# A change to a kernel

A Trainium2 kernel in raw Bass. Each change is traced through the code before it is run; then its result is given, and at the end why.

## The inputs

From the reference program:

~~~python
kernel_name = 'mk_hybrid_d2_jaxref_r8_d91d5f'
~~~

The reference program's inputs, by name, type and shape:

~~~text
L0_attn_a_x: float32 [32, 256, 128]
L0_attn_a_Wq: float32 [128, 128]
L0_attn_a_bq: float32 [128]
L0_attn_a_Wk: float32 [128, 128]
L0_attn_a_bk: float32 [128]
L0_attn_a_Wv: float32 [128, 128]
L0_attn_a_bv: float32 [128]
L0_attn_a_rel_emb: float32 [16, 511]
L0_attn_b_qkv_w: float32 [384, 128]
L0_attn_b_qkv_b: float32 [384]
L0_attn_b_out_w: float32 [128, 128]
L0_attn_b_out_b: float32 [128]
L0_ffn_Wg: float32 [8, 128]
L0_ffn_ln_scale: float32 [8, 128]
L0_ffn_ln_bias: float32 [8, 128]
L0_ffn_W1: float32 [8, 128, 32]
L0_ffn_b1: float32 [8, 32]
L0_ffn_W2: float32 [8, 32, 128]
L0_ffn_b2: float32 [8, 128]
L1_attn_a_Wq: float32 [128, 128]
L1_attn_a_bq: float32 [128]
L1_attn_a_Wk: float32 [128, 128]
L1_attn_a_bk: float32 [128]
L1_attn_a_Wv: float32 [128, 128]
L1_attn_a_bv: float32 [128]
L1_attn_a_Wo: float32 [128, 128]
L1_attn_a_bo: float32 [128]
L1_attn_a_rel_emb: float32 [257, 8]
L1_attn_b_w_qkv: float32 [3072, 128]
L1_attn_b_w_out: float32 [128, 1024]
L1_ffn_w_shared_in: float32 [128, 256]
L1_ffn_w_shared_out: float32 [128, 128]
L1_ffn_w1_shared: float32 [128, 256]
L1_ffn_w2: float32 [8, 128, 128]
L1_ffn_w_gate: float32 [128, 8]
L1_ffn_gate_bias: float32 [8]
~~~

## The kernel

This version passes the check below. Parts that the changes do not touch are left out, as marked.

~~~python
import numpy as np
import concourse.bass as bass
from concourse import mybir
from contextlib import ExitStack
F32 = mybir.dt.float32
BF16 = mybir.dt.bfloat16
ALU = mybir.AluOpType
ACT = mybir.ActivationFunctionType
AX = mybir.AxisListType
P = 128
D = 128
SEQ = 256
TPB = SEQ // P
NH = 16
DH = D // NH
# ... lines 16 to 24 left out
def chain(engine, sem, base):
    done = [0]
    def step(instruction):
        done[0] += 1
        instruction.then_inc(sem, 1)
    def settle(but=0):
        engine.wait_ge(sem, base + (done[0] - but))
    return step, settle, lambda: done[0]
def core(nc, ctx, n_batches):
    tiles = TPB * n_batches
    sb = lambda name, shape: ctx.enter_context(nc.sbuf_tensor(name, shape, F32))
    return {
        "nc": nc, "batches": n_batches, "tiles": tiles,
        "x": sb("x_stream", [P, tiles + PAD, D]),
        "moments": sb("moments", [P, tiles + PAD, 2]),
# ... lines 40 to 43 left out
        "psum": ctx.enter_context(nc.psum_tensor("banks", [P, 8, 512], F32)),
    }
def load_steps(c, ctx, x_dram, ident_dram):
# ... lines 47 to 49 left out
    sem = nc.alloc_semaphore
    x_loaded = [sem(f"x_loaded{k}") for k in range(n_chunks)]
    ident_loaded, zeroed, stats_done, moments_done = sem("ident_loaded"), sem("zeroed"), sem("l_stats"), sem("l_mom")
    stats = ctx.enter_context(nc.sbuf_tensor("l_stats_sb", [P, 8, 6], F32))
# ... lines 54 to 60 left out
        nc.vector.memset(c["moments"][:, c["tiles"]:, :], 0.0).then_inc(zeroed, 1)
# ... lines 62 to 86 left out
def rstd_steps(c, tag, double):
    nc = c["nc"]
    chain_sem, root_in, root_out = (nc.alloc_semaphore(tag + n) for n in ("r_chain", "r_in", "r_out"))
# ... lines 90 to 94 left out
    def take_rstd(dve):
        step, settle, steps = chain(dve, chain_sem, 0)
# ... lines 97 to 107 left out
        nc.vector.tensor_scalar(shifted, c["moments"][:, :, 1], LN_EPS, None, ALU.add).then_inc(root_in, 1)
# ... lines 109 to 113 left out
            step(nc.vector.tensor_tensor(shifted, shifted, c["moments"][:, :, 1], ALU.mult))
# ... lines 115 to 121 left out
def store_stage(c, out_dram):
    nc = c["nc"]
    with nc.cleanup_on_exit(), ExitStack() as ctx:
        stored = nc.alloc_semaphore("stored")
# ... lines 126 to 134 left out
def later(n, by=1):
    return not isinstance(n, int) or n >= by
def each_pair(engine, count, unit):
    for u in range(2):
        unit(u, u)
    with engine.Fori(1, count // 2) as pair:
        for u in range(2):
            unit(pair * 2 + u, u)
# ... lines 143 to 145 left out
        ins = engine.tensor_scalar(xh[:, t, :], c["x"][:, tile, :].rearrange("p a d -> p (a d)"),
                                      c["moments"][:, tile, 0], scale[:, tile], ALU.subtract, ALU.mult)
    return ins
def normalise_by_pool(pool, nc, c, xh, n, scale, centred, tiles=TPB):
    here = bass.ds(n * tiles, tiles)
    wide = lambda t: t.rearrange("p (t o) -> p t o", o=1).broadcast_to([P, tiles, D])
# ... lines 152 to 154 left out
MEASURE_STEPS = 2
def updater(c, ctx, tag, tiles=TPB):
    nc = c["nc"]
    sb = lambda name, shape: ctx.enter_context(nc.sbuf_tensor(tag + name, shape, F32))
    fresh, stats, fresh_moments = sb("fresh", [P, tiles, D]), sb("stats", [P, tiles, 6]), sb("fresh_moments", [P, tiles, 2])
    summed, added, measured = (nc.alloc_semaphore(tag + n) for n in ("summed", "added", "measured"))
    def add(n, delta):
        nc.vector.tensor_tensor(fresh[:, :, :], c["x"][:, bass.ds(n * tiles, tiles), :], delta, ALU.add).then_inc(summed, 1)
    def measure(dve, n, step, settle, part):
        if part == 0:
            for t in range(tiles):
                ins = nc.vector.bn_stats(stats[:, t, :], fresh[:, t, :])
            step(ins)
        elif part == 1:
            settle()
            nc.vector.tensor_scalar(c["x"][:, bass.ds(n * tiles, tiles), :], fresh[:, :, :], 0.0, None, ALU.add).then_inc(added, 1)
            for t in range(tiles):
                ins = nc.vector.bn_aggr(fresh_moments[:, t, :], stats[:, t, :])
            step(ins)
        else:
            settle()
            nc.vector.tensor_scalar(c["moments"][:, bass.ds(n * tiles, tiles), :], fresh_moments[:, :, :], 0.0, None,
                                    ALU.add).then_inc(measured, 1)
            dve.wait_ge(measured, n + 1)
    def close(dve, n, step, settle, delta):
        add(n, delta)
        dve.wait_ge(summed, n + 1)
        for part in range(3):
            measure(dve, n, step, settle, part)
    return fresh, summed, added, add, measure, close
def attention_bias_stage(c, w, x_dram, ident_dram):
    nc = c["nc"]
    scale = -1.0 / float(np.sqrt(DH))
    DEPTH = 4
    with nc.cleanup_on_exit(), ExitStack() as ctx:
        sb = lambda name, shape, dt=F32: ctx.enter_context(nc.sbuf_tensor("a_" + name, shape, dt))
        sem = lambda n: nc.alloc_semaphore("a_" + n)
# ... lines 192 to 203 left out
        prob = sb("prob", [P, DEPTH, TPB, SEQ])
# ... lines 205 to 208 left out
        fresh, summed, added, add, measure, close = updater(c, ctx, "a_")
# ... lines 210 to 212 left out
        passed = sem("passed")
        weights, bias_in, preset, cleared, bias_neg, bq_ready = (
            sem(n) for n in ("weights", "bias_in", "preset", "cleared", "bias_neg", "bq_ready"))
        xh_done, xt_ps, xt_sb, qk_ps, v_ps, qk_sb, v_sb, parts_done, pool_chain = (
            sem(n) for n in ("xh_done", "xt_ps", "xt_sb", "qk_ps", "v_ps", "qk_sb", "v_sb", "parts_done", "pool_chain"))
        s_ready, m_done, e_done, t_done, ce_done, co_done, av_done, o_done, f_ps, f_done, dve_chain = (
# ... lines 219 to 248 left out
        def _(pool):
# ... lines 250 to 254 left out
            def split(n, u):
# ... lines 256 to 258 left out
                step, settle, steps = chain(pool, pool_chain, n * 2)
# ... lines 260 to 270 left out
        def _(act):
# ... lines 272 to 274 left out
            def copy_xt(n, u):
                act.wait_ge(xt_ps, n + 1)
                if later(n, 2):
                    act.wait_ge(v_ps, n - 1)
                nc.scalar.activation(xt[:, u], ps_xt, ACT.Copy).then_inc(xt_sb, 1)
# ... lines 280 to 294 left out
            def copy_pt(n, s):
# ... lines 296 to 299 left out
                nc.scalar.activation(pt[:, g % 2, j], ps_t[:, s % 2].rearrange("p (k q) -> p k q", k=TPB),
                                     ACT.Copy).then_inc(co_done, 1)
            def copy_out(n, g):
# ... lines 303 to 305 left out
                nc.scalar.activation(ot[:, g, :], ps_o[:, g % 2, (g // 2) * SEQ:(g // 2 + 1) * SEQ],
                                     ACT.Copy).then_inc(o_done, 1)
# ... lines 308 to 333 left out
        def _(dve):
# ... lines 335 to 348 left out
            def maxima(n, s):
# ... lines 350 to 353 left out
                dve.sem_inc(passed, 1)
# ... lines 355 to 366 left out
            def divide(n, step, settle):
# ... lines 368 to 371 left out
                nc.vector.tensor_tensor(att[:, :, :].rearrange("p t (h d) -> p (t h) d", d=DH), outs[:, :, 0:DH],
                                                rec[:, :].rearrange("p (a o) -> p a o", o=1).broadcast_to([P, TPB * NH, DH]), ALU.mult).then_inc(f_done, 1)
# ... lines 374 to 376 left out
            def batch(n, u):
                step, settle, steps = chain(dve, dve_chain, (n - 1) * 3)
                for s in range(NH):
# ... lines 380 to 389 left out
                    if s in (6, 7, 8) and later(n):
                        dve.wait_ge(summed, n)
# ... lines 392 to 397 left out
            dve.wait_ge(weights, 16 * 5)
# ... lines 399 to 401 left out
            for g in range(NG):
                group = bias[:, g * GH:(g + 1) * GH]
                nc.vector.tensor_scalar(group, group, -1.0, None, ALU.mult).then_inc(bias_neg, 1)
# ... lines 405 to 408 left out
            last = c["batches"] - 1
            step, settle, steps = chain(dve, dve_chain, last * 3)
# ... lines 411 to 413 left out
        def _(pe):
            def transpose_x(n):
                pe.wait_ge(xh_done, n + 1)
                if later(n):
                    pe.wait_ge(xt_sb, n)
                    pe.wait_ge(v_sb, n - 1 if later(n, 2) else n)
                if later(n, 3):
                    pe.wait_ge(f_done, n - 2)
                for t in range(TPB):
                    ins = nc.tensor.transpose(ps_xt[:, t * P:(t + 1) * P], xh[:, t, :], c["ident"][:, :])
                ins.then_inc(xt_ps, 1)
# ... lines 425 to 458 left out
            def values(n, u, g):
# ... lines 460 to 498 left out
            pe.wait_ge(weights, 16 * 5)
# ... lines 500 to 507 left out
            last = c["batches"] - 1
# ... lines 509 to 513 left out
def causal_attention_stage(c, w):
    nc = c["nc"]
    scale = -1.0 / float(np.sqrt(CH))
    VISIT, DEPTH = 4, 8
    VISITS = NH // VISIT
    with nc.cleanup_on_exit(), ExitStack() as ctx:
        sb = lambda name, shape, dt=F32: ctx.enter_context(nc.sbuf_tensor("c_" + name, shape, dt))
        sem = lambda n: nc.alloc_semaphore("c_" + n)
# ... lines 522 to 527 left out
        sc, prob = sb("sc", [P, DEPTH, P + SEQ]), sb("prob", [P, DEPTH, P + SEQ])
        nmax = sb("nmax", [P, DEPTH, TPB])
        total, share = sb("total", [P, DEPTH, TPB]), sb("share", [P, DEPTH, TPB])
        pt = sb("pt", [P, VISIT, P + SEQ])
        ot = sb("ot", [P, NC, SEQ])
        fresh, summed, added, add, measure, close = updater(c, ctx, "c_")
# ... lines 534 to 537 left out
        weights, dve_chain = (sem(n) for n in ("weights", "dve_chain"))
        xh_done, xt_ps, xt_sb, piece_ps, act_pieces, dve_pieces = (
            sem(n) for n in ("xh_done", "xt_ps", "xt_sb", "piece_ps", "act_pieces", "dve_pieces"))
        passed, passed_pool, s_ready, m_done, e_done, inverted, n_done, t_done, ce_done, co_done, av_done, o_done, y_ps = (
            sem(n) for n in ("passed", "passed_pool", "s_ready", "m_done", "e_done", "inverted", "n_done", "t_done", "ce_done",
# ... lines 543 to 551 left out
        def _(sp):
            for dst, src in ((wq, "wq"), (wk, "wk"), (wv, "wv"), (mask, "mask")):
                sp.dma_start(dst[:, :], w[src]).then_inc(weights, 16)
            sp.dma_start(wo[:, :, :], w["wo"]).then_inc(weights, 16)
        @block.gpsimd
        def _(pool):
            def divide(n, s):
                at = s % DEPTH
                pool.wait_ge(inverted, n * NH + s + 1)
                pool.sem_inc(passed_pool, 1)
# ... lines 562 to 581 left out
        def _(act):
            take_roots(act)
            def copy_xt(n):
                act.wait_ge(xt_ps, n + 1)
                if later(n):
                    act.wait_ge(piece_ps, NPIECE * n)
                nc.scalar.activation(xt[:, :], ps_xt, ACT.Copy).then_inc(xt_sb, 1)
            def piece(n, u, i):
# ... lines 590 to 594 left out
                copy_piece(lambda out, in_: nc.scalar.activation(out, in_, ACT.Copy), n, u, i).then_inc(act_pieces, 1)
# ... lines 596 to 604 left out
            def copy_pt(n, s):
# ... lines 606 to 608 left out
                nc.scalar.activation(pt[:, s % VISIT, :], ps_t[:, s % 2, 0:P + SEQ], ACT.Copy).then_inc(co_done, 1)
            def copy_out(n, v):
# ... lines 611 to 613 left out
                nc.scalar.activation(ot[:, 2 * v:2 * v + 2, :].rearrange("p c t -> p (c t)"), ps_o, ACT.Copy).then_inc(o_done, 1)
# ... lines 615 to 641 left out
        def _(dve):
# ... lines 643 to 654 left out
            def maxima(n, s):
# ... lines 656 to 659 left out
                dve.sem_inc(passed, 1)
# ... lines 661 to 666 left out
            def invert(n, s):
# ... lines 668 to 671 left out
                nc.vector.reciprocal(share[:, at, :], total[:, at, :]).then_inc(inverted, 1)
# ... lines 673 to 684 left out
            dve.wait_ge(weights, n_weights)
# ... lines 686 to 695 left out
            def batch(n, u):
                step, settle, steps = chain(dve, dve_chain, (n - 1) * 2)
                for v in range(VISITS):
# ... lines 699 to 715 left out
                    if v < 3 and later(n):
                        if v == 0:
                            dve.wait_ge(summed, n)
# ... lines 719 to 722 left out
            last = c["batches"] - 1
            step, settle, steps = chain(dve, dve_chain, last * 2)
            dve.wait_ge(summed, last + 1)
            for part in range(3):
                measure(dve, last, step, settle, part)
        @block.tensor
        def _(pe):
            def transpose_x(n):
                pe.wait_ge(xh_done, n + 1)
                if later(n):
                    pe.wait_ge(act_pieces, HALF * n)
                for t in range(TPB):
                    ins = nc.tensor.transpose(ps_xt[:, t * P:(t + 1) * P], xh[:, t, :], c["ident"][:, :])
                ins.then_inc(xt_ps, 1)
            def piece(n, i):
                if i == 0:
                    pe.wait_ge(xt_sb, n + 1)
                elif i >= 2:
# ... lines 741 to 751 left out
            def scores(n, u, v):
# ... lines 753 to 756 left out
                for pair in range(2):
                    pr = 2 * v + pair
                    for t, span in reversed(SPAN):
                        for j in range(2):
                            rows = slice(j * CH, (j + 1) * CH)
                            ins = nc.tensor.matmul(ps_s[:, 2 * pair + j, span], q[rows, u, pr, t * P:(t + 1) * P],
                                                   k[rows, u, pr, 0:(t + 1) * P], start=True, stop=True, tile_position=(j * CH, 0))
                ins.then_inc(s_ready, 1)
            def transpose_p(n, s):
# ... lines 766 to 768 left out
                for i in range(3):
                    ins = nc.tensor.transpose(ps_t[:, s % 2, i * P:(i + 1) * P], prob[:, s % DEPTH, i * P:(i + 1) * P], c["ident"][:, :])
                ins.then_inc(t_done, 1)
            def values(n, u, v):
# ... lines 773 to 781 left out
                for pair in range(2):
                    for t in range(TPB):
                        for j in range(2):
                            i = 2 * pair + j
                            head = VISIT * v + i
                            queries = slice(pair * SEQ, (pair + 1) * SEQ) if t == 0 else slice(pair * SEQ + P, (pair + 1) * SEQ)
# ... lines 788 to 799 left out
            pe.wait_ge(weights, n_weights)
# ... lines 801 to 808 left out
            def batch(n, u):
                for v in range(VISITS):
                    (far, fv), (near, nv) = visit_after(n, v, 2), visit_after(n, v, 1)
                    if v == 0 and later(n):
                        pe.wait_ge(summed, n)
                    scores(far, u if v < 2 else 1 - u, fv)
                    values(n, u, v)
                    for k, i in enumerate(AT_VISIT[v][:3]):
                        if k == 1:
                            pe.wait_ge(o_done, n * VISITS + v + 1)
                        piece(n + 1, i)
                    if v == 3:
                        transpose_x(n + 2)
                    transpose_p(near, VISIT * nv)
                    transpose_p(near, VISIT * nv + 1)
                    for i in AT_VISIT[v][3:]:
                        piece(n + 1, i)
                    if v == 3:
                        project_out(n)
                    transpose_p(near, VISIT * nv + 2)
                    transpose_p(near, VISIT * nv + 3)
            each_pair(pe, c["batches"], batch)
def gated_expert_stage(c, w, tag, out_dram=None):
    nc = c["nc"]
    blocks = c["tiles"] // BT
    H = w["shared_out"].shape[0]
    HALF = NE // 2
    with nc.cleanup_on_exit(), ExitStack() as ctx:
        sb = lambda name, shape, dt=F32: ctx.enter_context(nc.sbuf_tensor(tag + name, shape, dt))
        sem = lambda n: nc.alloc_semaphore(tag + n)
# ... lines 839 to 855 stand in the diff
        n_weights = 16 * 6
        GATE = 16
        take_roots, take_rstd = rstd_steps(c, tag, double=False)
        block = ctx.enter_context(nc.Block())
        @block.sync
        def _(sp):
            for dst, src in ((w_in, "in"), (w_so, "shared_out"), (w2, "w2"), (wg, "gate"), (gbias, "gbias"), (order, "order")):
                sp.dma_start(dst[tuple(slice(None) for _ in dst.shape)], w[src]).then_inc(weights, 16)
            if out_dram is not None:
                dst = out_dram.rearrange("b (t p) d -> p (b t) d", p=P)
                def store(n, u):
                    here = bass.ds(n * BT, BT)
                    sp.wait_ge(added, n + 1)
                    sp.dma_start(dst[:, here, :], c["x"][:, here, :]).then_inc(stored, 16)
                each_pair(sp, blocks, store)
                sp.wait_ge(stored, 16 * blocks)
        @block.tensor
        def _(pe):
            def transpose_x(n):
                pe.wait_ge(xh_done, n + 1)
                if later(n):
                    pe.wait_ge(logit_sb, n)
                for t in range(BT):
                    ins = nc.tensor.transpose(ps_xt[:, t * P:(t + 1) * P], xh[:, t, :], c["ident"][:, :])
                ins.then_inc(xt_ps, 1)
            def logits(n, u):
                pe.wait_ge(xt_sb, n + 1)
                for t in range(BT):
                    ins = nc.tensor.matmul(ps_logit[:, t, :], xt[:, u, t * P:(t + 1) * P], wg[:, :], start=True, stop=True)
                ins.then_inc(logit_ps, 1)
            def hidden(n, u, k):
                if k or later(n):
                    pe.wait_ge(hid_done, n * 2 + k)
                for ab in range(2):
                    ins = nc.tensor.matmul(ps_ab[:, ab], w_in[:, k, ab, :], xt[:, u], start=True, stop=True)
                ins.then_inc(ab_ps, 1)
            def shared(n, u):
                pe.wait_ge(hid_done, n * 2 + 1)
                if later(n):
                    pe.wait_ge(summed, n)
                for t in range(BT):
                    ins = nc.tensor.matmul(ps_so[:, t * P:(t + 1) * P], hid[:, u, 0, t * P:(t + 1) * P], w_so[:, :], start=True, stop=True)
                ins.then_inc(so_ps, 1)
            def routed(n, u, k):
                if k == 0:
                    pe.wait_ge(hid_done, n * 2 + 2)
                if k >= 2:
                    pe.wait_ge(r_used, n * 4 + k - 1)
                elif later(n):
                    pe.wait_ge(r_used, n * 4 + k - 1)
                for t in range(2):
                    tile, half = (k // 2) * 2 + t, k % 2
                    ins = nc.tensor.matmul(ps_r[:, (k % 2) * 2 + t], hid[:, u, 1, tile * P:(tile + 1) * P],
                                           w2[:, half * HALF:(half + 1) * HALF, :].rearrange("p e d -> p (e d)"), start=True, stop=True)
                ins.then_inc(r_ps, 1)
            pe.wait_ge(weights, n_weights)
            transpose_x(0)
# ... lines 913 to 927 stand in the diff
        @block.gpsimd
        def _(pool):
            def norm(n):
                if later(n):
                    pool.wait_ge(xt_ps, n)
                normalise_by_pool(pool, nc, c, xh, n, c["rstd"], centred, BT).then_inc(xh_done, 1)
            pool.wait_ge(rstd_done, 1)
            norm(0)
            norm(1)
            each_pair(pool, blocks, lambda n, u: norm(n + 2))
        @block.scalar
        def _(act):
            take_roots(act)
            def copy_xt(n, u):
                act.wait_ge(xt_ps, n + 1)
                if later(n, 2):
                    act.wait_ge(ab_ps, (n - 1) * 2)
                nc.scalar.activation(xt[:, u], ps_xt, ACT.Copy).then_inc(xt_sb, 1)
            def silu(n, k):
                act.wait_ge(ab_ps, n * 2 + k + 1)
# ... lines 948 to 1014 stand in the diff
                        else:
# ... lines 1016 to 1046 stand in the diff
EH = 32
NHALF = NE * EH // P
def pick_step(nc, i, picked, values, order, peak, cand):
    wide = lambda t: t.rearrange("p (a o) -> p a o", o=1).broadcast_to([P, BT, NE])
    if i == 0:
        return nc.vector.tensor_reduce(peak, values, AX.X, ALU.max)
    if i == 1:
        return nc.vector.tensor_tensor(cand, values, wide(peak), ALU.is_equal)
    if i == 2:
        return nc.vector.tensor_tensor(cand, cand, order, ALU.mult)
    if i == 3:
        return nc.vector.tensor_reduce(peak, cand, AX.X, ALU.max)
    return nc.vector.tensor_tensor(picked, cand, wide(peak), ALU.is_equal)
def expert_stage(c, w, tag):
    nc = c["nc"]
    blocks = c["tiles"] // BT
    with nc.cleanup_on_exit(), ExitStack() as ctx:
        sb = lambda name, shape, dt=F32: ctx.enter_context(nc.sbuf_tensor(tag + name, shape, dt))
        sem = lambda n: nc.alloc_semaphore(tag + n)
        w1, w1s, b1 = sb("w1", [P, NE, EH]), sb("w1s", [P, NE, EH]), sb("b1", [P, NHALF])
        lns, lnb, wg = (sb(n, [P, NE]) for n in ("lns", "lnb", "wg"))
        own = sb("own", [P, NHALF, NE])
        foldsum = sb("foldsum", [P, NHALF])
        folded = sb("folded", [P, NHALF, NE])
        w2, b2 = sb("w2", [P, NHALF, D]), sb("b2", [P, D])
        spread32, spread = sb("spread32", [NE, NHALF, P]), sb("spread", [P, NHALF, P], BF16)
        order = sb("order", [P, BT, NE])
        xh, xt = sb("xh", [P, BT, D]), sb("xt", [P, 2, BTOK])
        hid, masked = (sb(n, [P, 2, NHALF, BTOK]) for n in ("hid", "masked"))
        peak, cand, picked = sb("peak", [P, BT]), sb("cand", [P, BT, NE]), sb("picked", [P, BT, NE])
        pick32, pick16 = sb("pick32", [P, 2, BTOK]), sb("pick16", [P, 2, BTOK], BF16)
        fresh, summed, added, add, measure, close = updater(c, ctx, tag, BT)
        ps_xt, ps_h, ps_small, ps_pick, ps_mask, ps_y = (
            c["psum"][:, 0], c["psum"][:, 1:3], c["psum"][:, 3], c["psum"][:, 4], c["psum"][:, 5:7], c["psum"][:, 7])
        ps_logit = ps_small[:, 0:BT * NE].rearrange("p (t e) -> p t e", e=NE)
        ps_fold = ps_small[:, 64:64 + NHALF * NE].rearrange("p (t e) -> p t e", e=NE)
        weights, zeroed, rstd_done, centred, fold_ps, ready, w_chain, dve_chain = (
            sem(n) for n in ("weights", "zeroed", "rstd_done", "centred", "fold_ps", "ready", "w_chain", "dve_chain"))
        xh_done, xt_ps, xt_sb, h_ps, logit_ps, h_sb, picked_done, pick_ps, pick_sb, mask_ps, masked_done, y_ps = (
            sem(n) for n in ("xh_done", "xt_ps", "xt_sb", "h_ps", "logit_ps", "h_sb", "picked_done", "pick_ps", "pick_sb",
# ... lines 1087 to 1089 left out
        block = ctx.enter_context(nc.Block())
        @block.sync
        def _(sp):
            for dst, src in ((w1, "w1"), (b1, "b1"), (lns, "lns"), (lnb, "lnb"), (wg, "wg"), (own, "own"), (w2, "w2"),
                             (spread32, "spread"), (order, "order")):
                sp.dma_start(dst[tuple(slice(None) for _ in dst.shape)], w[src]).then_inc(weights, 16)
            sp.wait_ge(zeroed, 1)
            sp.dma_start(b2[0:NE, :], w["b2"]).then_inc(weights, 16)
        @block.tensor
        def _(pe):
            pe.wait_ge(weights, n_weights)
            for k in range(NHALF):
                ins = nc.tensor.matmul(ps_fold[:, k, :], w1[:, k * NE // NHALF:(k + 1) * NE // NHALF, :].rearrange("p e h -> p (e h)"),
# ... lines 1103 to 1105 left out
            def transpose_x(n):
                pe.wait_ge(xh_done, n + 1)
                if later(n):
                    pe.wait_ge(xt_sb, n)
                for t in range(BT):
                    ins = nc.tensor.transpose(ps_xt[:, t * P:(t + 1) * P], xh[:, t, :], c["ident"][:, :])
                ins.then_inc(xt_ps, 1)
            def products(n, u):
# ... lines 1114 to 1117 left out
                for t in range(BT):
                    ins = nc.tensor.matmul(ps_logit[:, t, :], xt[:, u, t * P:(t + 1) * P], wg[:, :], start=True, stop=True)
                ins.then_inc(logit_ps, 1)
                for k in range(NHALF):
                    ins = nc.tensor.matmul(ps_h[:, k], w1s[:, k * NE // NHALF:(k + 1) * NE // NHALF, :].rearrange("p e h -> p (e h)"),
                                           xt[:, u], start=True, stop=True)
                ins.then_inc(h_ps, 1)
            def pick(n):
# ... lines 1126 to 1128 left out
                for t in range(BT):
                    ins = nc.tensor.transpose(ps_pick[0:NE, t * P:(t + 1) * P], picked[:, t, :], c["ident"][:, :])
# ... lines 1131 to 1138 left out
            def back(n, u):
                pe.wait_ge(masked_done, n + 1)
                if later(n):
                    pe.wait_ge(summed, n)
                for t in range(BT):
# ... lines 1144 to 1148 left out
            def unit(n, u):
                products(n + 1, 1 - u)
                spread_picks(n, u)
                transpose_x(n + 2)
                if later(n):
                    back(n - 1, 1 - u)
                pick(n + 1)
# ... lines 1156 to 1159 left out
            each_pair(pe, blocks, unit)
            back(blocks - 1, (blocks - 1) % 2)
        @block.gpsimd
        def _(pool):
            def norm(n):
                if later(n):
                    pool.wait_ge(xt_ps, n)
                normalise_by_pool(pool, nc, c, xh, n, c["rstd2"], centred, BT).then_inc(xh_done, 1)
            pool.wait_ge(rstd_done, 1)
# ... lines 1169 to 1172 left out
        def _(act):
            take_roots(act)
            def copy_xt(n, u):
                act.wait_ge(xt_ps, n + 1)
                if later(n, 2):
                    act.wait_ge(h_ps, n - 1)
                nc.scalar.activation(xt[:, u], ps_xt, ACT.Copy).then_inc(xt_sb, 1)
            def ahead(n, u):
                act.wait_ge(h_ps, n + 1)
                if later(n, 2):
                    act.wait_ge(masked_done, n - 1)
                for k in range(NHALF):
                    ins = nc.scalar.activation(hid[:, u, k, :], ps_h[:, k], ACT.Gelu, bias=b1[:, k:k + 1])
                ins.then_inc(h_sb, 1)
                copy_xt(n + 1, 1 - u)
                act.wait_ge(pick_ps, n + 1)
                if later(n, 2):
                    act.wait_ge(y_ps, n - 1)
                nc.scalar.activation(pick16[0:NE, u, :], ps_pick[0:NE, :], ACT.Copy)
                nc.scalar.activation(pick32[0:NE, u, :], ps_pick[0:NE, :], ACT.Copy).then_inc(pick_sb, 1)
# ... lines 1193 to 1197 left out
        def _(dve):
# ... lines 1199 to 1203 left out
            dve.sem_inc(rstd_done, 1)
            w_step, w_settle, _ = chain(dve, w_chain, 0)
            dve.wait_ge(weights, n_weights)
# ... lines 1207 to 1216 left out
            def choose(n, step, settle):
                dve.wait_ge(logit_ps, n + 1)
# ... lines 1219 to 1237 left out
            def unit(n, u):
                step, settle, steps = chain(dve, dve_chain, n * 6)
                choose(n + 1, step, settle)
                mask(n, u)
                if later(n):
                    finish(n - 1, step, settle)
                else:
                    dve.sem_inc(dve_chain, MEASURE_STEPS)
                assert steps() == (6 if later(n) else 4)
            choose(0, w_step, w_settle)
            each_pair(dve, blocks, unit)
            step, settle, steps = chain(dve, dve_chain, blocks * 6)
# ... lines 1250 to 1252 left out
def linear_attention_stage(c, w):
# ... lines 1254 to 1256 left out
    with nc.cleanup_on_exit(), ExitStack() as ctx:
        sb = lambda name, shape, dt=F32: ctx.enter_context(nc.sbuf_tensor("b_" + name, shape, dt))
        sem = lambda n: nc.alloc_semaphore("b_" + n)
        wq, wk, wv, wo, bv, bk_row, bo = (sb(n, [P, D]) for n in ("wq", "wk", "wv", "wo", "bv", "bk_row", "bo"))
        bqk, own, causal = sb("bqk", [P, 2]), sb("own", [P, NH * VW]), sb("causal", [P, P])
        order, wq_by, wk_row_by = sb("order", [P, P]), sb("wq_by", [P, D]), sb("wk_row_by", [P, 2, D])
# ... lines 1263 to 1273 left out
        fresh, summed, added, add, measure, close = updater(c, ctx, "b_")
# ... lines 1275 to 1279 left out
        weights, preset, rstd_done, centred, dve_chain, measure_chain, passed, ordered, order_ps, placed = (
            sem(n) for n in ("weights", "preset", "rstd_done", "centred", "dve_chain", "measure_chain", "passed", "ordered",
                             "order_ps", "placed"))
        xh_done, xt_ps, xt_sb, qk_ps, v_ps, raw_done, qk_sb, v_sb, kn_sum, kn_done, kv_ps, kv_sb = (
            sem(n) for n in ("xh_done", "xt_ps", "xt_sb", "qk_ps", "v_ps", "raw_done", "qk_sb", "v_sb", "kn_sum", "kn_done",
                             "kv_ps", "kv_sb"))
        s_ready, m_done, av_done, o_done, f_ps, f_done, at_ps, at_sb, y_ps, y_used = (
            sem(n) for n in ("s_ready", "m_done", "av_done", "o_done", "f_ps", "f_done", "at_ps", "at_sb", "y_ps", "y_used"))
# ... lines 1288 to 1291 left out
        def _(sp):
            for dst, src in ((wq, "wq"), (wk, "wk"), (wv, "wv"), (wo, "wo"), (bv, "bv"), (bk_row, "bk_row"), (bo, "bo"),
                             (bqk, "bqk"), (own, "own"), (causal, "causal")):
                sp.dma_start(dst[:, :], w[src]).then_inc(weights, 16)
        @block.gpsimd
        def _(pool):
            def norm(n):
                if later(n):
                    pool.wait_ge(xt_ps, n)
                normalise_by_pool(pool, nc, c, xh, n, c["rstd"], centred).then_inc(xh_done, 1)
# ... lines 1302 to 1305 left out
            pool.wait_ge(rstd_done, 1)
            norm(0)
            norm(1)
            def features(n, u):
# ... lines 1310 to 1312 left out
                pool.sem_inc(passed, 1)
# ... lines 1314 to 1326 left out
        def _(act):
            take_roots(act)
            def copy_xt(n, u):
                act.wait_ge(xt_ps, n + 1)
                if later(n, 2):
                    act.wait_ge(v_ps, n - 1)
                nc.scalar.activation(xt[:, u], ps_xt, ACT.Copy).then_inc(xt_sb, 1)
# ... lines 1334 to 1339 left out
            def copy_out(n, half):
# ... lines 1341 to 1343 left out
                nc.scalar.activation(ot[:, 2 * half:2 * half + 2, :].rearrange("p g q -> p (g q)"), ps_o,
                                     ACT.Copy).then_inc(o_done, 1)
            def copy_att(n):
# ... lines 1347 to 1349 left out
                nc.scalar.activation(att_t[:, :], ps_at, ACT.Copy).then_inc(at_sb, 1)
# ... lines 1351 to 1365 left out
        def _(dve):
            take_rstd(dve)
            dve.sem_inc(rstd_done, 1)
# ... lines 1369 to 1381 left out
            def state(n, u):
# ... lines 1383 to 1385 left out
                nc.vector.tensor_tensor(kv[:, u, :, 0:KV], ps_kv.rearrange("p (h v) -> p h v", v=KV), own_by[:, :, :],
                                        ALU.mult).then_inc(kv_sb, 1)
            def mask(n, k):
# ... lines 1389 to 1392 left out
                nc.vector.tensor_tensor(am[:, k].rearrange("p b i t q -> p (b i t) q"),
                                        ps_s[:, two].rearrange("p b (j q) -> p (b j) q", q=P), every_block, ALU.mult).then_inc(m_done, 1)
            def divide(n, step, settle):
# ... lines 1396 to 1401 left out
                nc.vector.tensor_tensor(att[:, :, :].rearrange("p t (h d) -> p (t h) d", d=DH), outs[:, :, 0:DH],
                                        rec[:, :].rearrange("p (a o) -> p a o", o=1).broadcast_to([P, TPB * NH, DH]),
                                        ALU.mult).then_inc(f_done, 1)
            def divide_chain(n):
                return chain(dve, dve_chain, n * 2)[0:2]
            def measure_all(n):
                step, settle, steps = chain(dve, measure_chain, n * MEASURE_STEPS)
                dve.wait_ge(summed, n + 1)
# ... lines 1410 to 1412 left out
            def add_result(n):
                dve.wait_ge(y_ps, n + 1)
                nc.vector.tensor_tensor(delta[:, :, :], ps_y.rearrange("p (t d) -> p t d", t=TPB),
                                        bo[:, :].rearrange("p (o d) -> p o d", o=1).broadcast_to([P, TPB, D]), ALU.add).then_inc(y_used, 1)
# ... lines 1417 to 1430 left out
            dve.wait_ge(weights, n_weights)
# ... lines 1432 to 1450 left out
            last = c["batches"] - 1
# ... lines 1452 to 1455 left out
        def _(pe):
            def transpose_x(n):
                pe.wait_ge(xh_done, n + 1)
                if later(n):
                    pe.wait_ge(raw_done, n)
                for t in range(TPB):
                    ins = nc.tensor.transpose(ps_xt[:, t * P:(t + 1) * P], xh[:, t, :], c["ident"][:, :])
                ins.then_inc(xt_ps, 1)
# ... lines 1464 to 1495 left out
            def values(n, u, k):
# ... lines 1497 to 1562 left out
            last = c["batches"] - 1
# ... lines 1564 to 1568 left out
NUNIT = P // UQ
REL_W = SEQ + P - 1
def attention_relative_stage(c, w):
    nc = c["nc"]
    scale = -1.0 / float(np.sqrt(DH))
    with nc.cleanup_on_exit(), ExitStack() as ctx:
        sb = lambda name, shape, dt=F32: ctx.enter_context(nc.sbuf_tensor("r_" + name, shape, dt))
        sem = lambda n: nc.alloc_semaphore("r_" + n)
# ... lines 1577 to 1587 left out
        prob = sb("prob", [P, 4, 2, SEQ])
# ... lines 1589 to 1591 left out
        fresh, summed, added, add, measure, close = updater(c, ctx, "r_")
# ... lines 1593 to 1595 left out
        weights, preset, bq_ready, table_chain, table_done, pool_chain, dve_chain = (
            sem(n) for n in ("weights", "preset", "bq_ready", "table_chain", "table_done", "pool_chain", "dve_chain"))
# ... lines 1598 to 1604 left out
        STEPS = NUNIT // 2
# ... lines 1606 to 1615 left out
        def _(sp):
# ... lines 1617 to 1620 left out
            def stack_up(n, u):
                sp.wait_ge(parts_done, n + 1)
                for t in range(NTERM):
                    for side in range(2):
                        row = side * P // 2 + t * DH
# ... lines 1626 to 1633 left out
        def _(pool):
# ... lines 1635 to 1640 left out
            def split(n, u):
# ... lines 1642 to 1646 left out
                step, settle, steps = chain(pool, pool_chain, n * 1)
# ... lines 1648 to 1661 left out
        def _(act):
            take_roots(act)
            def copy_xt(n, u):
                act.wait_ge(xt_ps, n + 1)
                if later(n, 2):
                    act.wait_ge(v_ps, n - 1)
                nc.scalar.activation(xt[:, u], ps_xt, ACT.Copy).then_inc(xt_sb, 1)
# ... lines 1669 to 1752 left out
        def _(dve):
# ... lines 1754 to 1791 left out
            def batch(n, u):
                step, settle, steps = chain(dve, dve_chain, (n - 1) * 3)
# ... lines 1794 to 1810 left out
            step, settle, steps = chain(dve, table_chain, 0)
# ... lines 1812 to 1830 left out
            last = c["batches"] - 1
            step, settle, steps = chain(dve, dve_chain, last * 3)
# ... lines 1833 to 1838 left out
        def _(pe):
            def transpose_x(n):
                pe.wait_ge(xh_done, n + 1)
                if later(n):
                    pe.wait_ge(xt_sb, n)
                    pe.wait_ge(v_sb, n - 1 if later(n, 2) else n)
                if later(n, 3):
                    pe.wait_ge(f_done, n - 2)
                for t in range(TPB):
                    ins = nc.tensor.transpose(ps_xt[:, t * P:(t + 1) * P], xh[:, t, :], c["ident"][:, :])
                ins.then_inc(xt_ps, 1)
# ... lines 1850 to 1868 left out
            def scores(n, u, visit):
# ... lines 1870 to 1881 left out
                for s in (2 * visit, 2 * visit + 1):
                    for i in range(2):
                        q0 = (2 * s + i) * UQ
                        for j in range(UQ):
                            both, at = pair_stack(u, q0 + j), P - 1 - (q0 + j)
                            row, width = j * NH * TPB, NH * TPB
# ... lines 1888 to 1899 left out
            def values(n, u, g):
# ... lines 1901 to 1960 left out
            last = c["batches"] - 1
# ... lines 1962 to 1964 left out
def lay_out(inputs):
# ... lines 1966 to 2015 left out
    hidden = a["L1_ffn_w_shared_out"].shape[0]
# ... lines 2017 to 2057 left out
~~~

## The check

Each version is built for the chip and then run in the instruction-level simulator with its race detector on. The run must end, and the outputs must be finite and agree with the reference within bounds. A version can fail by a data race, a semaphore race, a deadlock, NaN or inf, wrong values, a read of memory that it has not written, or a refusal by the build. The simulator fills memory that was never written with NaN and refuses most reads of bytes that still belong to an earlier tile.

## Change 1, to the kernel above

~~~diff
--- before.py
+++ after.py
@@ -839,17 +839,20 @@
         w_in = sb("w_in", [P, 2, 2, H])
         w_so, w2, wg = sb("w_so", [P, D]), sb("w2", [P, NE, D]), sb("wg", [P, NE])
         gbias, order = sb("gbias", [P, BT, NE]), sb("order", [P, BT, NE])
+        TWO = 2 * BT
         xh, xt = sb("xh", [P, BT, D]), sb("xt", [P, 2, BTOK])
         gate = sb("gate", [P, 2, BTOK])
         hid = sb("hid", [P, 2, 2, BTOK])
-        logit, prob, left, cand, pick1, pick2 = (sb(n, [P, BT, NE]) for n in ("logit", "prob", "left", "cand", "pick1", "pick2"))
-        weight = sb("weight", [P, 2, BT, NE])
-        peak, total = sb("peak", [P, BT]), sb("total", [P, BT])
-        fresh, summed, added, add, measure, close = updater(c, ctx, tag, BT)
+        logit, prob, left, cand, pick1, pick2 = (
+            sb(n, [P, TWO, NE]) for n in ("logit", "prob", "left", "cand", "pick1", "pick2"))
+        weight = sb("weight", [P, TWO, NE])
+        peak, total = sb("peak", [P, TWO]), sb("total", [P, TWO])
+        fresh, stats, fresh_moments = sb("fresh", [P, 2, BT, D]), sb("stats", [P, BT, 6]), sb("fresh_moments", [P, BT, 2])
         ps_xt, ps_ab, ps_r, ps_so = c["psum"][:, 0], c["psum"][:, 1:3], c["psum"][:, 3:7], c["psum"][:, 7]
         ps_logit = ps_xt[:, 0:BT * NE].rearrange("p (t e) -> p t e", e=NE)
-        weights, stored, rstd_done, centred, dve_chain, gate_chain = (
-            sem(n) for n in ("weights", "stored", "rstd_done", "centred", "dve_chain", "gate_chain"))
+        weights, stored, rstd_done, centred, dve_chain, gate_chain, summed, added, measured, r_final, passed, stat_chain = (
+            sem(n) for n in ("weights", "stored", "rstd_done", "centred", "dve_chain", "gate_chain", "summed", "added", "measured",
+                             "r_final", "passed", "stat_chain"))
         xh_done, xt_ps, xt_sb, logit_ps, logit_sb, exp_in, exp_out, ab_ps, gate_sb, hid_done, so_ps, r_ps, r_used, weighed = (
             sem(n) for n in ("xh_done", "xt_ps", "xt_sb", "logit_ps", "logit_sb", "exp_in", "exp_out", "ab_ps", "gate_sb",
                              "hid_done", "so_ps", "r_ps", "r_used", "weighed"))
@@ -913,15 +916,16 @@
             logits(0, 0)
             hidden(0, 0, 0)
             transpose_x(1)
+            logits(1, 1)
             hidden(0, 0, 1)
             def unit(n, u):
+                transpose_x(n + 2)
                 shared(n, u)
                 routed(n, u, 0)
-                logits(n + 1, 1 - u)
+                logits(n + 2, u)
+                hidden(n + 1, 1 - u, 0)
                 routed(n, u, 1)
-                hidden(n + 1, 1 - u, 0)
                 routed(n, u, 2)
-                transpose_x(n + 2)
                 hidden(n + 1, 1 - u, 1)
                 routed(n, u, 3)
             each_pair(pe, blocks, unit)
@@ -948,67 +952,103 @@
                 if later(n):
                     act.wait_ge(hid_done, n * 2 + k - 1)
                 nc.scalar.activation(gate[:, k, :], ps_ab[:, 0], ACT.Silu).then_inc(gate_sb, 1)
-            def exp(n):
-                act.wait_ge(exp_in, n + 1)
+            def exp(pair):
+                act.wait_ge(exp_in, pair + 1)
+                if later(pair):
+                    act.wait_ge(weighed, pair)
                 nc.scalar.activation(prob[:, :, :], logit[:, :, :], ACT.Exp).then_inc(exp_out, 1)
-            def ahead(n, u):
-                exp(n)
-                silu(n, 0)
-                copy_xt(n + 1, 1 - u)
-                silu(n, 1)
+            def copy_x(n, u):
+                act.wait_ge(r_final, n + 1)
+                nc.scalar.activation(c["x"][:, bass.ds(n * BT, BT), :], fresh[:, u], ACT.Copy).then_inc(added, 1)
             copy_xt(0, 0)
-            ahead(0, 0)
-            each_pair(act, blocks, lambda n, u: ahead(n + 1, 1 - u))
+            silu(0, 0)
+            copy_xt(1, 1)
+            silu(0, 1)
+            exp(0)
+            def pair_of_units(pair):
+                n = pair * 2
+                copy_xt(n + 2, 0)
+                if later(pair):
+                    copy_x(n - 1, 1)
+                silu(n + 1, 0)
+                silu(n + 1, 1)
+                copy_xt(n + 3, 1)
+                copy_x(n, 0)
+                silu(n + 2, 0)
+                exp(pair + 1)
+                silu(n + 2, 1)
+            pair_of_units(0)
+            with act.Fori(1, blocks // 2) as pair:
+                pair_of_units(pair)
+            copy_x(blocks - 1, 1)
         @block.vector
         def _(dve):
             take_rstd(dve)
             dve.sem_inc(rstd_done, 1)
-            wide = lambda t: t.rearrange("p (a o) -> p a o", o=1).broadcast_to([P, BT, NE])
+            wide = lambda one: one[:, :].rearrange("p (a o) -> p a o", o=1).broadcast_to([P, TWO, NE])
+            every = lambda row: row[:, 0:1, :].broadcast_to([P, TWO, NE])
             def multiply(n, u, k):
                 dve.wait_ge(gate_sb, n * 2 + k + 1)
                 if later(n, 2):
                     dve.wait_ge(r_ps if k else so_ps, n * 4 - 4 if k else n - 1)
                 nc.vector.tensor_tensor(hid[:, u, k, :], gate[:, k, :], ps_ab[:, 1], ALU.mult).then_inc(hid_done, 1)
-            def gate_front(n, g_step, g_settle):
-                dve.wait_ge(logit_ps, n + 1)
-                nc.vector.tensor_tensor(logit[:, :, :], ps_logit, gbias[:, :, :], ALU.add).then_inc(logit_sb, 1)
-                dve.wait_ge(logit_sb, n + 1)
-                g_step(nc.vector.tensor_reduce(peak[:, :], logit[:, :, :], AX.X, ALU.max))
-                g_settle()
-                nc.vector.tensor_tensor(logit[:, :, :], logit[:, :, :], wide(peak[:, :]), ALU.subtract).then_inc(exp_in, 1)
-            def gate_back(n, u, i, g_step, g_settle):
+            def add_bias(pair, u):
+                dve.wait_ge(logit_ps, pair * 2 + u + 1)
+                nc.vector.tensor_tensor(logit[:, u * BT:(u + 1) * BT, :], ps_logit, gbias[:, :, :], ALU.add).then_inc(logit_sb, 1)
+            def gate_front(pair, step, settle):
+                dve.wait_ge(logit_sb, pair * 2 + 2)
+                step(nc.vector.tensor_reduce(peak[:, :], logit[:, :, :], AX.X, ALU.max))
+                settle()
+                nc.vector.tensor_tensor(logit[:, :, :], logit[:, :, :], wide(peak), ALU.subtract).then_inc(exp_in, 1)
+            def gate_pick(i, picked, values, step):
                 if i == 0:
-                    dve.wait_ge(exp_out, n + 1)
-                    g_step(nc.vector.tensor_reduce(total[:, :], prob[:, :, :], AX.X, ALU.add))
+                    step(nc.vector.tensor_reduce(peak[:, :], values[:, :, :], AX.X, ALU.max))
+                elif i == 1:
+                    step(nc.vector.tensor_tensor(cand[:, :, :], values[:, :, :], wide(peak), ALU.is_equal))
+                elif i == 2:
+                    step(nc.vector.tensor_tensor(cand[:, :, :], cand[:, :, :], every(order), ALU.mult))
+                elif i == 3:
+                    step(nc.vector.tensor_reduce(peak[:, :], cand[:, :, :], AX.X, ALU.max))
+                else:
+                    step(nc.vector.tensor_tensor(picked[:, :, :], cand[:, :, :], wide(peak), ALU.is_equal))
+            def gate_back(pair, i, step, settle):
+                if i == 0:
+                    dve.wait_ge(exp_out, pair + 1)
+                    step(nc.vector.tensor_reduce(total[:, :], prob[:, :, :], AX.X, ALU.add))
                     return
-                g_settle()
+                settle()
                 if i == 1:
-                    g_step(nc.vector.reciprocal(total[:, :], total[:, :]))
+                    step(nc.vector.reciprocal(total[:, :], total[:, :]))
                 elif i == 2:
-                    g_step(nc.vector.tensor_tensor(prob[:, :, :], prob[:, :, :], wide(total[:, :]), ALU.mult))
+                    step(nc.vector.tensor_tensor(prob[:, :, :], prob[:, :, :], wide(total), ALU.mult))
                 elif i < 8:
-                    g_step(pick_step(nc, i - 3, pick1[:, :, :], prob[:, :, :], order[:, :, :], peak[:, :], cand[:, :, :]))
+                    gate_pick(i - 3, pick1, prob, step)
                 elif i == 8:
-                    g_step(nc.vector.scalar_tensor_tensor(left[:, :, :], pick1[:, :, :], -2.0, prob[:, :, :], ALU.mult, ALU.add))
+                    step(nc.vector.scalar_tensor_tensor(left[:, :, :], pick1[:, :, :], -2.0, prob[:, :, :], ALU.mult, ALU.add))
                 elif i < 14:
-                    g_step(pick_step(nc, i - 9, pick2[:, :, :], left[:, :, :], order[:, :, :], peak[:, :], cand[:, :, :]))
+                    gate_pick(i - 9, pick2, left, step)
                 elif i == 14:
-                    g_step(nc.vector.tensor_tensor(pick1[:, :, :], pick1[:, :, :], pick2[:, :, :], ALU.add))
+                    step(nc.vector.tensor_tensor(pick1[:, :, :], pick1[:, :, :], pick2[:, :, :], ALU.add))
                 else:
-                    nc.vector.tensor_tensor(weight[:, u, :, :], prob[:, :, :], pick1[:, :, :], ALU.mult).then_inc(weighed, 1)
-            def add_shared(n):
+                    nc.vector.tensor_tensor(weight[:, :, :], prob[:, :, :], pick1[:, :, :], ALU.mult).then_inc(weighed, 1)
+            def add_shared(n, u):
                 dve.wait_ge(so_ps, n + 1)
-                add(n, ps_so.rearrange("p (t d) -> p t d", t=BT))
-                dve.wait_ge(summed, n + 1)
-                dve.wait_ge(weighed, n + 1)
+                if later(n, 2):
+                    dve.wait_ge(added, n - 1)
+                nc.vector.tensor_tensor(fresh[:, u], c["x"][:, bass.ds(n * BT, BT), :], ps_so.rearrange("p (t d) -> p t d", t=BT),
+                                        ALU.add).then_inc(summed, 1)
             def add_routed(n, u, k, step, settle, between=None):
                 dve.wait_ge(r_ps, n * 4 + k + 1)
+                if k == 0:
+                    dve.wait_ge(summed, n + 1)
+                elif k % 2:
+                    dve.wait_ge(r_used, n * 4 + k)
                 for e in range(HALF):
                     for t in range(2):
                         tile, expert = (k // 2) * 2 + t, (k % 2) * HALF + e
-                        acc = fresh[:, tile, :]
+                        acc = fresh[:, u, tile, :]
                         ins = nc.vector.scalar_tensor_tensor(acc, ps_r[:, (k % 2) * 2 + t, e * D:(e + 1) * D],
-                                                             weight[:, u, tile, expert:expert + 1], acc, ALU.mult, ALU.add)
+                                                             weight[:, u * BT + tile, expert:expert + 1], acc, ALU.mult, ALU.add)
                         last = e == HALF - 1 and t == 1
                         if last:
                             ins.then_inc(r_used, 1)
@@ -1016,31 +1056,68 @@
                             step(ins)
                         if between:
                             between(e * 2 + t)
-                        if not last:
+                        if not last and (e or t):
                             settle(but=1)
-                dve.wait_ge(r_used, n * 4 + k + 1)
+            def measure(n, u):
+                step, settle, steps = chain(dve, stat_chain, n * MEASURE_STEPS)
+                for t in range(BT):
+                    ins = nc.vector.bn_stats(stats[:, t, :], fresh[:, u, t, :])
+                step(ins)
+                settle()
+                dve.sem_inc(passed, 1)
+                for t in range(BT):
+                    ins = nc.vector.bn_aggr(fresh_moments[:, t, :], stats[:, t, :])
+                step(ins)
+                settle()
+                nc.vector.tensor_scalar(c["moments"][:, bass.ds(n * BT, BT), :], fresh_moments[:, :, :], 0.0, None,
+                                        ALU.add).then_inc(measured, 1)
+                assert steps() == MEASURE_STEPS
             dve.wait_ge(weights, n_weights)
             g_step, g_settle, g_steps = chain(dve, gate_chain, 0)
+            add_bias(0, 0)
+            multiply(0, 0, 0)
+            add_bias(0, 1)
             gate_front(0, g_step, g_settle)
-            multiply(0, 0, 0)
             multiply(0, 0, 1)
-            for i in range(GATE):
-                gate_back(0, 0, i, g_step, g_settle)
-            def unit(n, u):
-                step, settle, steps = chain(dve, dve_chain, n * (4 * 7 + MEASURE_STEPS))
-                g_step, g_settle, g_steps = chain(dve, gate_chain, (n + 1) * GATE)
-                add_shared(n)
+            for i in range(16):
+                gate_back(0, i, g_step, g_settle)
+            assert g_steps() == GATE
+            dve.wait_ge(weighed, 1)
+            STEPS = 4 * 7
+            def unit(n, u, pair):
+                step, settle, steps = chain(dve, dve_chain, n * STEPS)
+                g_step, g_settle, g_steps = chain(dve, gate_chain, (pair + 1) * GATE)
+                add_shared(n, u)
+                if out_dram is None and u == 0 and later(n):
+                    measure(n - 1, 1)
                 add_routed(n, u, 0, step, settle)
-                gate_front(n + 1, g_step, g_settle)
+                add_bias(pair + 1, u)
+                if u:
+                    gate_front(pair + 1, g_step, g_settle)
+                multiply(n + 1, 1 - u, 0)
                 add_routed(n, u, 1, step, settle)
-                multiply(n + 1, 1 - u, 0)
-                add_routed(n, u, 2, step, settle, lambda i: gate_back(n + 1, 1 - u, i, g_step, g_settle))
+                add_routed(n, u, 2, step, settle, (lambda i: gate_back(pair + 1, i, g_step, g_settle)) if u else None)
                 multiply(n + 1, 1 - u, 1)
-                add_routed(n, u, 3, step, settle, lambda i: gate_back(n + 1, 1 - u, 8 + i, g_step, g_settle))
-                for part in range(3):
-                    measure(dve, n, step, settle, part)
-                assert steps() == 4 * 7 + MEASURE_STEPS and g_steps() == GATE
-            each_pair(dve, blocks, unit)
+                add_routed(n, u, 3, step, settle, (lambda i: gate_back(pair + 1, 8 + i, g_step, g_settle) if i < 7 else None) if u else None)
+                dve.wait_ge(r_used, n * 4 + 4)
+                dve.sem_inc(r_final, 1)
+                if u:
+                    gate_back(pair + 1, 15, g_step, g_settle)
+                if u == 0 and out_dram is None:
+                    measure(n, 0)
+                if u:
+                    dve.wait_ge(weighed, pair + 2)
+                    assert g_steps() == GATE
+                assert steps() == STEPS
+            def pair_of_units(pair):
+                unit(pair * 2, 0, pair)
+                unit(pair * 2 + 1, 1, pair)
+            pair_of_units(0)
+            with dve.Fori(1, blocks // 2) as pair:
+                pair_of_units(pair)
+            if out_dram is None:
+                measure(blocks - 1, 1)
+                dve.wait_ge(measured, blocks)
 BT = 4
 BTOK = BT * P
 NE = 8
~~~

### Trace

1. The diff, hunk by hunk.
- Buffers: `logit`, `prob`, `left`, `cand`, `pick1`, `pick2` go from [P,4,8] to [P,8,8]. `weight` becomes one [P,8,8], `peak` and `total` become [P,8], and `fresh` becomes [P,2,4,128]. `updater` is replaced by local tensors, and `r_final`, `passed`, `stat_chain` are new semaphores.
- PE: `logits` runs two blocks ahead, and `transpose_x(n + 2)` moves to the head of `unit`.
- ACT: `exp` runs per pair, `copy_x` writes `c["x"]`, and the order is rewritten as `pair_of_units`.
- DVE: gating runs per pair, `add_shared` writes `fresh[:, u]`, some settles in `add_routed` go, and `measure` is split off.

2. Space and legality. `fresh` grows by 4·128·4 = 2048 bytes. The six gate tensors grow by 128 bytes each, `peak` and `total` by 16 each, and `weight` is unchanged: about 2.8 KiB per partition. Every DVE operand still starts at partition 0. `copy_x` reads and writes F32 SBUF on ACT, which is legal. `every(order)` broadcasts the size-1 middle axis of `row[:, 0:1, :]` to 8, a zero-step read; it needs the rows of `order` to be equal over t. The fill is in left-out lines, but the shape [P, BT, NE] serves per-expert tie breaking.

3. Bank 0 holds both `ps_xt` and `ps_logit`. Can the earlier logits collide there? PE emits T0, logits0, hidden(0,0), T1, logits1, hidden(0,1), then per unit T(n+2), logits(n+2). `transpose_x(n)` waits `logit_sb` >= n, so T2 needs 2, given by `add_bias(0,0)` and `add_bias(0,1)`. `logits(2)` waits `xt_sb` >= 3, which is ACT's copy of T2. For T(n+2) in the middle, `logit_sb` n+2 comes from `add_bias` of block n+1, issued in DVE unit n-1. Each bank-0 access thus follows the preceding one by a semaphore.

4. `xt[:, u]` reuse. `copy_xt(n)` waits `ab_ps` >= (n-1)*2. For n=2 that is 2, both hiddens of block 0; logits0 is earlier on PE, where matmuls complete in program order by the Trainium skill's TensorE page. For n=3 it is 4, both hiddens of block 1, with logits1 earlier. Safe.

5. Does the start deadlock? ACT: copy0, silu(0,0), copy1, silu(0,1), exp0. DVE: add_bias0, multiply(0,0), add_bias1, front, multiply(0,1). T1 needs `logit_sb` 1, logits1 needs `xt_sb` 2 (after silu(0,0), which needs only `ab_ps` 1), and hidden(0,1) needs `hid_done` 1. All are reached. exp0 gets `exp_in` 1 from `gate_front(0)`, and DVE then finishes 16 gate parts.

6. Unit 0 and unit 1. PE runs T2, shared0, routed(0,0); ACT copy2 gives `xt_sb` 3, logits2 runs, and hidden(1,0) needs `hid_done` 2. ACT silu(1,0) gives `gate_sb` 3, which `multiply(1,1,0)` awaits after `add_bias(1,0)` (`logit_ps` 3). hidden(1,1) needs `hid_done` 3, available. DVE ends with `r_final` 1. ACT waits in copy3 for T3, the head of PE unit 1, needing `logit_sb` 3, already met. copy_x(0) then has `r_final` 1, and silu(2,0) needs hidden(2,0) at `hid_done` 4. exp(1) needs `exp_in` 2, which comes before DVE's `multiply(2,0,0)`; that needs `gate_sb` 5, issued before exp(1). `gate_back(1,0)` needs `exp_out` 2. silu(2,1) needs `hid_done` 5. No cycle.

7. A middle pair and the end. In unit 2 `add_shared` waits `added` >= 1, made by copy_x(0); unit 3 waits 2, made by copy_x(1), which ACT reaches after copy4 (T4 heads PE unit 2). In the last pair n = blocks-2: ACT reaches copy_xt(blocks+1) and silu(blocks,1), PE reaches T(blocks+1) and hidden(blocks,1), DVE reaches multiply(blocks,1) and add_bias for blocks+1. Pool's `norm(n + 2)` also ends at blocks+1, as before the change, so no larger pad index of `x` is used.

8. Removed settles in `add_routed`. Does the missing settle after e=0,t=0 expose a stale accumulator? The next instruction uses t=1, another tile; after it `settle(but=1)` waits for the first step, before e=1,t=0. k=1 returns to tiles 0,1 and waits `r_used` n*4+1; k=2 moves to tiles 2,3, whose writer was covered by `summed` n+1; k=3 waits n*4+3. Step 7 (e=3,t=0) precedes the `r_used` instruction on the FIFO DVE, so the waited completion is the later one. Each k has 7 steps, 28 in all, matching STEPS.

9. Gate counts. `gate_front` gives 1 step, parts 0 to 14 give 15, part 15 incs `weighed`: 16 = GATE. In u=1, k=2 runs parts 0..7, k=3 runs 8..14, and 15 follows. The assertion holds.

10. `weight` lost its double buffer. It is rewritten by part 15 only after `r_used` n*4+4 of the odd unit, the last reader, and `weighed` pair+2 is waited before the next unit. `prob` is rewritten by exp(pair+1) after `weighed` pair+1. `logit` is rewritten by `add_bias` of the next pair after DVE has seen `exp_out`.

11. `fresh` and `c["x"]`. ACT reads `fresh[:, u]` after `r_final` n+1, itself after `r_used` n*4+4. The slot is rewritten only past `added` n-1, which counts block n-2. `copy_x` runs in order 0,1,2,…, so SP's `added` n+1 names the right block. Pool's read of x block n precedes through `xh_done`, the transpose, hidden, routed and `r_final`.

12. `measure`. Block 0 at the end of unit 0 (stat_chain 0..2), block 1 in unit 2 after `add_shared` wrote the other slot (2..4), and the last after the loop. Statistics come from `fresh`, equal to what `copy_x` stores. With `out_dram` set no later stage needs moments.

13. ACT's last `copy_x` is awaited by no engine when `out_dram` is None. Before the change ACT also ended on unconsumed work: copy_xt(blocks+1) with its `xt_sb` increment had no PE waiter. The block's exit therefore has to complete engine work before `cleanup_on_exit` reuses anything, and the same exit covers the copy.

14. PSUM banks 1 to 7 keep their guards: hidden by `hid_done`, shared by `summed` n, routed by `r_used`; hid slots by `so_ps` n-1 and `r_ps` n*4-4. No fault was found. The riskiest new access is ACT's cross-engine copy out of `fresh[:, u]`, closed by `dve.wait_ge(r_used, n * 4 + 4)` before `r_final` and by `dve.wait_ge(added, n - 1)`. The forecast is a pass, with the residual doubt at the stage exit.

Verdict before the run: it passes the check (chance of passing: 82 in 100).

### Result

The version passed the check. It also gave the right result on a Trainium2 chip.

## Why change 1 passed

A near version failed with a data race:

~~~text
RaceCondition: Single-core race (core 0)
WRITE(g0_weight) without proper synchronization with prior op READ(g0_weight) which is DVE instruction #5437, but this WRITE is only synchronized with DVE instructions through #5436.
[cut]
~~~

From that version to this one:

~~~diff
--- before.py
+++ after.py
@@ -1100,8 +1100,8 @@
                 multiply(n + 1, 1 - u, 1)
                 add_routed(n, u, 3, step, settle, (lambda i: gate_back(pair + 1, 8 + i, g_step, g_settle) if i < 7 else None) if u else None)
+                dve.wait_ge(r_used, n * 4 + 4)
+                dve.sem_inc(r_final, 1)
                 if u:
                     gate_back(pair + 1, 15, g_step, g_settle)
-                dve.wait_ge(r_used, n * 4 + 4)
-                dve.sem_inc(r_final, 1)
                 if u == 0 and out_dram is None:
                     measure(n, 0)
~~~

The easiest place to break was `weight`, which the change merges from `[P, 2, BT, NE]` indexed by `u` into one `[P, TWO, NE]` buffer rewritten whole once per pair. In an odd unit, `gate_back(pair + 1, 15, g_step, g_settle)` overwrites it, and that unit's `add_routed(n, u, 3, ...)` reads it as a scalar operand until its last instruction. That instruction increments `r_used` and takes no `step`. The `settle()` inside `gate_back` waits only on `gate_chain`, which reaches back to part 14, issued just before that last reader.

`dve.wait_ge(r_used, n * 4 + 4)`, placed before part 15, supplies the missing order. The near version has it after part 15. Its message fits: the write to `g0_weight` is ordered through #5436 only, and the read is #5437. Likely #5436 is part 14 and #5437 the last `scalar_tensor_tensor` of k=3.

The rule comes from the message: program order on DVE does not count, and a rewrite needs a wait or an explicit drain that covers the last read. The Trainium skill calls the VectorE queue FIFO and measures stale read-after-write; it does not measure this write-after-read. Whether the near version harms a chip: not run. `sem_inc(r_final, 1)` moved with the wait and is not what the message names.

The trace in hindsight. The forecast was right. Step 10 decided it: `weight` is rewritten "only after `r_used` n*4+4 of the odd unit, the last reader", which is the order that the near version lacks. Step 14 ranked the `fresh[:, u]` copy as riskiest instead, yet named the same `r_used` wait as the line that closes it.

One step errs in part: step 13 says that ACT also ended on unconsumed work before the change. There `copy_xt(n + 1, 1 - u)` was followed by `silu(n, 1)`, whose `gate_sb` is awaited by DVE's `multiply(n, u, 1)`, so the old gated stage is no precedent for a last copy that nothing awaits. Recounts agree: 7 steps times 4 is 28; 1 plus 15 gate steps is 16; space grows by 2048 + 768 + 32 = 2848 bytes.

Two steps rested on left-out matter: step 2 on equal rows of `order`, and step 13 on the block's exit finishing ACT's last `copy_x`. The pass, and the right result on the chip, settle both for these inputs, along with the deadlock doubt of steps 5 to 7.

To carry over. When a change merges a double-buffered operand into one buffer, find its last reader and check that a wait or an explicit drain before the rewrite covers that very instruction. A settle on another chain may stop one instruction short.
